# A change to a kernel

A Trainium2 kernel in raw Bass. Each change is traced through the code before it is run; then its result is given, and at the end why.

## The inputs

From the reference program:

~~~python
kernel_name = 'mk_macaron_d1_jaxref_r8_190ac3'
~~~

The reference program's inputs, by name, type and shape:

~~~text
L0_attn_queries: float32 [16, 256, 128]
L0_attn_keys: float32 [1, 512, 128]
L0_attn_values: float32 [1, 512, 128]
L0_attn_Wq_w: float32 [128, 128]
L0_attn_Wq_b: float32 [128]
L0_attn_Wk_w: float32 [128, 128]
L0_attn_Wk_b: float32 [128]
L0_attn_Wv_w: float32 [128, 128]
L0_attn_Wv_b: float32 [128]
L0_ffn_ln_scale: float32 [128]
L0_ffn_ln_bias: float32 [128]
L0_ffn_gate_w: float32 [8, 128]
L0_ffn_Wg: float32 [8, 128, 256]
L0_ffn_Wu: float32 [8, 128, 256]
L0_ffn_Wd: float32 [8, 256, 128]
L0_ffn_sWg: float32 [128, 256]
L0_ffn_sWu: float32 [128, 256]
L0_ffn_sWd: float32 [256, 128]
~~~

## The kernel

This version passes the check below. Parts that the changes do not touch are left out, as marked.

~~~python
from contextlib import ExitStack
import numpy as np
import concourse.bass as bass
from concourse import mybir
F32 = mybir.dt.float32
F32R = mybir.dt.float32r
ALU = mybir.AluOpType
ACT = mybir.ActivationFunctionType
AX = mybir.AxisListType
P = 128
NB, S, H = 16, 256, 128
KEYS, NH, DH = 512, 16, 8
NE, TOPK, INTER = 8, 2, 256
LN_EPS, TOPK_EPS = 1e-5, 1e-5
GT = 4
GTOK = GT * P
NG = NB * S // GTOK
EXP = NE + 1
STEPS = 2 * EXP
KB = KEYS // P
HI, HJ = 4, 4
WCOLS = 2 * INTER + 2 * H
LAG = 3
PRE = 6
RAW = 3
QROWS = 96
LN_VAR = 7
RT, RT_SILU = 27, 7
RING_KINDS = ("S", "PROJ", "YT", "MT")
IN_C, IN_K = 7 * 16, 8 * 16
POOL_SETS = 8
PLACED = 16 * 16
def build(nc, d):
    with ExitStack() as ctx:
        def sb(name, shape, dt=F32):
            return ctx.enter_context(nc.sbuf_tensor(name, shape, dt))
        def sem(name):
            return ctx.enter_context(nc.semaphore(name))
        psum = ctx.enter_context(nc.psum_tensor("psum", [P, 8, 512], F32))
        x = sb("x", [P, NG, GTOK])
        ident = sb("ident", [P, P])
# ... lines 42 to 48 left out
        stats = sb("stats", [P, GT, 6])
# ... lines 50 to 54 left out
        zT = sb("zT", [P, GTOK])
# ... lines 56 to 64 left out
        ones = sb("ones", [P, P])
# ... lines 66 to 87 left out
        wk = sb("wk", [P, HI, QROWS])
        wvT = sb("wvT", [P, H])
        bq = sb("bq", [QROWS, HI])
        bk = sb("bk", [QROWS, HI])
        bv = sb("bv", [P, H])
        head_ind = sb("head_ind", [P, HJ])
        q_stack = sb("q_stack", [P, HI, GTOK], F32R)
        k_parts = q_stack
        yT_hi, yT_lo = zT_hi[:, 0, :], zT_lo[:, 0, :]
        q_fp = sb("q_fp", [QROWS, 2, GTOK])
        neg_max = sb("neg_max", [P, 2, GT, HJ])
        max_stage = sb("max_stage", [P, GT, P], F32R)
        probs = sb("probs", [P, 2, HJ, GTOK])
        k_fp, keysT, valuesT = probs[0:QROWS, 0, :, :], probs[:, 1, 0, :], probs[:, 1, 1, :]
        v_fp = probs[:, 1, 2, :].rearrange("p (k c) -> p k c", k=KB)
        wq_raw = probs[:, 1, 3, 0:HI * QROWS].rearrange("p (i c) -> p i c", i=HI)
        acc_a, acc_b, num, den = (staging[:, n * GTOK:(n + 1) * GTOK] for n in range(4))
        rden = out_T[:]
        in_c, in_k = sem("in_consts"), sem("in_attention")
# ... lines 107 to 111 left out
        k_ready, k_rounded, k_split, k_stacked = sem("k_ready"), sem("k_rounded"), sem("k_split"), sem("k_stacked")
# ... lines 113 to 119 left out
        gate_ready, up_ready, bc_ready, down_done = sem("gate_ready"), sem("up_ready"), sem("bc_ready"), sem("down_done")
        silu_ready, up_used, h_ready = sem("silu_ready"), sem("up_used"), sem("h_ready")
        hi_ready, lo_ready = sem("hi_ready"), sem("lo_ready")
        out_copied, out_turned, x_updated = sem("out_copied"), sem("out_turned"), sem("x_updated")
        s_filled, s_freed = sem("s_filled"), sem("s_freed")
        m_filled, m_freed = sem("m_filled"), sem("m_freed")
        q_rounded, q_ready = sem("q_rounded"), sem("q_ready")
        y_rounded, y_split, y_added = sem("y_rounded"), sem("y_split"), sem("y_added")
        max_hi, max_lo = sem("max_hi"), sem("max_lo")
        av_done, acc_copied, placed = sem("av_done"), sem("acc_copied"), sem("placed")
        recip_done, att_done, x_attended = sem("recip_done"), sem("att_done"), sem("x_attended")
        stored = sem("stored")
        G_BANK, U_BANK, BC_BANK, OUT_BANK, Z_BANK, R_BANK = (0, 1), (2, 3), 4, 5, 6, 7
        S_BANK, A_BANK, B_BANK, M_BANK = (0, 2), 4, 5, (6, 7)
        KP_BANK, VP_BANK, GS_BANK = (0, 1, 2, 3), 4, 5
        def bank(b, rows=P):
            return psum[0:rows, b, :]
        def of_group(buf, g):
            return buf[:, bass.ds(g, 1), :].rearrange("p a n -> p (a n)")
        block = ctx.enter_context(nc.Block())
        def ffn_windows(eng, window):
            window(0, 0, PRE, False)
            with eng.Fori(0, NG - 1) as g:
                window(g, PRE, PRE + STEPS, False)
            window(NG - 1, PRE, STEPS, True)
        def group_step(g, k):
            return (g + 1, k - STEPS) if k >= STEPS else (g, k)
        AT_STATS, AT_NORM, AT_STATS2, AT_TURN, AT_COPY, AT_SPLIT, AT_LOGITS = 6, 7, 8, 8, 9, 10, 10
        AT_ROUTE = {11: 0, 12: 1, 14: 2, 15: 3, 16: 4, 17: 5}
        AT_ROUTE_SILU, AT_ROUTE_TURN, AT_ROUTE_COPY = 13, 18, 19
        AT_OUT, AT_OUT_TURN, AT_UPDATE = STEPS + LAG, STEPS + LAG + 1, STEPS + LAG + 2
        def att_events(k, last):
            dg, r = divmod(k, HI * KB)
            i, kb = divmod(r, KB)
            u = HI * dg + i
            ahead = u + (2 if kb == KB - 1 else 1)
            def maxima(j):
                return [] if last and ahead >= HI else [("M", ahead, (kb + 1) % GT, j)]
            out = maxima(0) + [("S", u, kb, 0)] + maxima(1) + [("S", u, kb, 1)] + maxima(2) + [("AV", k - 1)] + maxima(3)
            if kb == 0 and not (last and u + 2 >= HI):
                out += [("PROJ", u + 2)]
            if i == 1 and not last:
                out += {1: [("LN", dg + 1)], 2: [("YT", dg + 1, 0), ("YT", dg + 1, 1)]}.get(kb, [])
            if kb == KB - 1 and not (last and u + 1 >= HI):
                out += [("MT", u + 1)]
            if kb == 0 and i in (0, 2):
                out += [("EVAC", 2 * dg + i // 2 - 1)]
            if kb == KB - 1 and i == 0:
                out += [("POST", dg - 1)]
            return out
        def number(events, start):
            out = []
            for ev in events:
                out.append((*ev, start) if ev[0] in RING_KINDS else ev)
                start += ev[0] in RING_KINDS
            return out
        STEP0 = KB
        EARLY_USES = 4
        first_maxima = [("M", 0, qt, j) for qt in range(GT) for j in range(HJ)]
        beside = {6: [("LN", 0)], 8: [("YT", 0, 0), ("YT", 0, 1)], 10: [("PROJ", 0)], 12: [("PROJ", 1)]}
        beside.update({k: first_maxima[2 * (k - 13):2 * (k - 12)] for k in range(13, STEPS)})
        opening = first_maxima[2 * (STEPS - 13):] + [("MT", 0)] + [("M", 1, 0, j) for j in range(HJ)]
        opening += [e for k in range(STEP0) for e in att_events(k, False)
                    if not (e[0] in ("AV", "EVAC", "POST") and e[1] < 0)]
        RING0 = EARLY_USES + sum(e[0] in RING_KINDS for e in opening)
        opening = number(opening, EARLY_USES - RING0)
        uses = -RING0
        for k, events in beside.items():
            beside[k] = number(events, uses)
            uses += sum(e[0] in RING_KINDS for e in events)
        middle = number([e for k in range(STEP0, STEP0 + HI * KB) for e in att_events(k, False)], 0)
        RING = sum(e[0] in RING_KINDS for e in middle)
        final = [e for k in range(STEP0, HI * KB) for e in att_events(k, True)]
# ... lines 193 to 196 left out
        RING_END = sum(e[0] in RING_KINDS for e in final)
        assert RING % 2 == 0
        def ring_uses(events):
            mt, sc = {}, {}
            for ev in opening + (events if events is not opening else []):
                if ev[0] == "MT":
                    mt[ev[1]] = ev[-1]
                if ev[0] == "S" and ev[3] == 1:
                    sc[ev[1] * KB + ev[2]] = ev[-1]
            return mt, sc
        def ring_bank(use):
            if use < EARLY_USES - RING0:
                return (Z_BANK, R_BANK)[(RING0 + use) % 2]
            return S_BANK[(RING0 + use) % 2]
        def att_windows(eng, window):
            window(0, opening)
            with eng.Fori(0, NG - 1) as g:
                window(g, middle)
            window(NG - 1, final)
        @block.sync
        def _(sp):
            def load_x(g):
                sp.dma_start(x[:, g, :].rearrange("p (b n) -> p b n", b=2),
                             d["x"][2 * g:2 * g + 2].rearrange("b (p t) f -> p b (t f)", t=2)).then_inc(in_x[g], 16)
            def load_expert(e):
                if e >= RAW:
                    sp.wait_ge(w_split, e - RAW + 1)
                wg, wu, wd = (d["sWg"], d["sWu"], d["sWd"]) if e == 0 else (d["Wg"][e - 1], d["Wu"][e - 1], d["Wd"][e - 1])
                r = e % RAW
                sp.dma_start(w_raw[:, r, 0:INTER], wg).then_inc(in_w[r], 16)
                sp.dma_start(w_raw[:, r, INTER:2 * INTER], wu).then_inc(in_w[r], 16)
                sp.dma_start(w_raw[:, r, 2 * INTER:].rearrange("p (i n) -> p i n", i=2),
                             wd.rearrange("(i p) n -> p i n", i=2)).then_inc(in_w[r], 16)
            load_x(0)
            for to, of in ((ident[:], "c_ident"), (expert_ind[:], "c_expert"), (lower[:].rearrange("p e f -> p (e f)"), "c_lower"),
                           (head_ind[:], "c_head"), (gate_t[:], "gate_t"), (ln_scale[:], "ln_scale"), (ln_bias[:], "ln_bias")):
                sp.dma_start(to, d[of]).then_inc(in_c, 16)
            for e in range(EXP):
                load_expert(e)
                if e == RAW - 1:
                    load_x(1)
            for g in range(2, NG):
                load_x(g)
            half = 2 * DH
            def place(g):
                sp.wait_ge(acc_copied, 2 * g + 2)
                sp.wait_ge(att_done, g)
                for to, of, t0, f0 in ((num, acc_a, 0, 0), (num, acc_b, half, 0), (den, acc_a, 0, half), (den, acc_b, half, half)):
                    for j in range(HJ):
                        sp.dma_start(to[32 * j + t0:32 * j + t0 + half, :],
                                     of[32 * j + f0:32 * j + f0 + half, :]).then_inc(placed, 16)
            with sp.Fori(0, NG) as g:
                place(g)
            with sp.Fori(0, NG) as g:
                sp.wait_ge(x_updated, g + (NG + 1))
                for b in range(2):
                    sp.dma_start(d["out"][bass.ds(2 * g + b, 1)].rearrange("b (p t) f -> (b p) (t f)", t=2),
                                 x[:, bass.ds(g, 1), b * S:(b + 1) * S].rearrange("p a n -> p (a n)")).then_inc(stored, 16)
            sp.wait_ge(stored, 16 * NB)
        @block.tensor
        def _(pe):
            mm = nc.tensor.matmul
            def three(out, w, wl, m, ml, start, stop):
                mm(out, w, m, start=start, stop=False)
                mm(out, w, ml, start=False, stop=False)
                return mm(out, wl, m, start=False, stop=stop)
            def turn(out, in_):
                return nc.tensor.transpose(out, in_, ident[:])
# ... lines 265 to 269 left out
            def ffn(ph):
                base, groups = ph * NG * STEPS, ph * NG
                def prep_z(g):
                    pe.wait_ge(ln_done, g + 2 * groups + 1)
                    if not (isinstance(g, int) and g == 0):
                        pe.wait_ge(x_updated, g + groups - 1)
                    for t in range(GT):
                        last = turn(psum[:, Z_BANK, t * P:(t + 1) * P], z[:, t, :])
                    last.then_inc(z_turned, 1)
                def prep_logits(g):
                    pe.wait_ge(z_copied, g + groups + 1)
                    pe.wait_ge(route_copied, g + groups)
                    for t in range(GT):
                        last = mm(psum[:, R_BANK, t * NE:(t + 1) * NE], zT[:, t * P:(t + 1) * P], gate_s[:, 0, :],
                                  start=True, stop=True)
                    last.then_inc(logits_ready, 1)
                def turn_route(g):
                    pe.wait_ge(rt_step, g * RT + (groups * RT + RT))
                    for t in range(GT):
                        last = turn(psum[:, R_BANK, t * P:(t + 1) * P], route[:, t, :].bitcast(F32))
                    last.then_inc(route_turned, 1)
# ... lines 291 to 309 left out
                def down(g, s):
                    n = g * STEPS + (s + base)
                    e, i = divmod(s, 2)
                    pe.wait_ge(lo_ready, n + 1)
                    if s == 0:
                        pe.wait_ge(out_copied, g + groups)
                    if ph == 1 and isinstance(g, int) and g == 0 and s == 0:
                        pe.wait_ge(acc_copied, 2 * NG)
                    c = 2 * INTER + i * H
                    three(bank(OUT_BANK), w_hi[:, e, c:c + H], w_lo[:, e, c:c + H], h_hi[:, s % LAG, :],
                          h_lo[:, s % LAG, :], s == 0, s == STEPS - 1).then_inc(down_done, 1)
                def broadcast(g, s):
                    e = s // 2 - 1
                    if ph == 0 and e == 0:
                        pe.wait_ge(sel_set, 1)
                    if e == 0:
                        pe.wait_ge(route_copied, g + groups + 1)
                    pe.wait_ge(h_ready, g * (2 * NE) + (groups * 2 * NE + 2 * e))
                    mm(bank(BC_BANK), expert_sel[:, e, :], of_group(route_T, g % 2),
                       start=True, stop=True).then_inc(bc_ready, 1)
                def finish(g, last_group):
                    pe.wait_ge(out_copied, g + groups + 1)
                    if last_group:
                        pe.wait_ge(h_ready, (groups + NG) * 2 * NE)
                    else:
                        pe.wait_ge(z_copied, g + groups + 2)
                    for t in range(GT):
                        last = turn(psum[:, BC_BANK if last_group else Z_BANK, t * P:(t + 1) * P], out_T[:, t * P:(t + 1) * P])
                    last.then_inc(out_turned, 1)
# ... lines 339 to 365 left out
                def run():
                    if ph == 1:
                        pe.wait_ge(s_freed, RING * (NG - 1) + RING0 + RING_END)
                    ffn_windows(pe, window)
                return {"turn": lambda: prep_z(0), "logits": lambda: prep_logits(0), "run": run}
            first, second = ffn(0), ffn(1)
            def attend(g0, events):
                mt_use, s_use = ring_uses(events)
                def claim(use):
                    if use >= 2 - RING0:
                        pe.wait_ge(s_freed, g0 * RING + (RING0 + use - 1))
                    return ring_bank(use)
                for ev in events:
# ... lines 379 to 383 left out
                    if kind == "S":
                        _, u, kb, jp, _ = ev
                        i = u % HI
                        if kb == 0 and jp == 0:
                            pe.wait_ge(s_freed, g0 * RING + (RING0 + mt_use[u] + 1))
                        b = claim(use)
                        for j in (2 * jp, 2 * jp + 1):
# ... lines 391 to 393 left out
                    elif kind == "M":
                        _, u, qt, j = ev
                        i = u % HI
                        if qt == 0 and j == 0:
                            pe.wait_ge(q_ready, g0 * HI + (u + 1))
                        r = 16 * u + 4 * qt + j
                        if r == 0:
# ... lines 401 to 414 left out
                    elif kind == "YT":
                        _, dg, half, _ = ev
                        pe.wait_ge(ln_done, g0 + (dg + NG + 1))
                        b = claim(use)
                        for t in range(2):
# ... lines 420 to 430 left out
                    elif kind == "AV":
                        k = ev[1]
                        dg, r = divmod(k, HI * KB)
                        i, kb = divmod(r, KB)
                        pe.wait_ge(s_freed, g0 * RING + (RING0 + s_use[k] + 1))
                        if isinstance(g0, int) and g0 == 0 and k == 0:
                            pe.wait_ge(x_updated, NG)
                            pe.wait_ge(v_padded, HI)
                        if kb == 0 and i % 2 == 0 and 2 * dg + i // 2 - 1 >= 0:
                            pe.wait_ge(acc_copied, g0 * 2 + (2 * dg + i // 2 - 1))
                        for j in range(HJ):
                            last = mm(psum[32 * j:32 * j + 32, A_BANK if i < 2 else B_BANK, :],
                                      v_pad[:, kb, i, j, :], probs[:, kb % 2, j, :],
                                      start=(i % 2 == 0 and kb == 0), stop=(i % 2 == 1 and kb == KB - 1))
                        last.then_inc(av_done, 1)
            first["turn"]()
            first["logits"]()
            pe.wait_ge(in_k, IN_K)
            for i in range(HI):
                mm(bank(KP_BANK[i], QROWS), wk[:, i, :], keysT, start=True, stop=True).then_inc(k_projected, 1)
            for kb in range(KB):
                last = mm(psum[:, VP_BANK, kb * H:(kb + 1) * H], valuesT[:, kb * P:(kb + 1) * P], wvT[:],
# ... lines 453 to 462 left out
        def _(act):
            for to, of in ((wk[:].rearrange("p i c -> p (i c)"), "wk"), (keysT, "keysT"), (wvT[:], "wvT"), (valuesT, "valuesT"),
                           (wq_raw.rearrange("p i c -> p (i c)"), "wq"), (bq[:], "bq"), (bk[:], "bk"), (bv[:], "bv")):
                act.dma_start(to, d[of]).then_inc(in_k, 16)
            def round_expert(e):
                act.wait_ge(in_w[e % RAW], 48 * (e // RAW + 1))
                nc.scalar.copy(w_hi[:, e, :], w_raw[:, e % RAW, :]).then_inc(w_rounded, 1)
            def ffn(ph):
                base, groups = ph * NG * STEPS, ph * NG
                def copy_z(g):
                    act.wait_ge(z_turned, g + groups + 1)
                    act.wait_ge(z_split, g + groups)
                    act.wait_ge(logits_ready, g + groups)
                    if ph == 1:
                        act.wait_ge(y_split, NG)
                    nc.scalar.copy(zT[:], bank(Z_BANK)).then_inc(z_copied, 1)
                def route_silu(g):
                    act.wait_ge(rt_step, g * RT + (groups * RT + RT_SILU))
                    nc.scalar.activation(r_silu[:], r_c[:], ACT.Silu).then_inc(rt_silu, 1)
                def copy_route(g):
                    act.wait_ge(route_turned, g + groups + 1)
                    nc.scalar.copy(of_group(route_T, g % 2), bank(R_BANK)).then_inc(route_copied, 1)
                def copy_out(g):
                    act.wait_ge(down_done, g * STEPS + (base + STEPS))
                    act.wait_ge(out_turned, g + groups)
                    nc.scalar.copy(out_T[:], bank(OUT_BANK)).then_inc(out_copied, 1)
                def gates(g, s):
                    n = g * STEPS + (s + base)
                    act.wait_ge(gate_ready, n + 1)
                    if not (ph == 0 and isinstance(g, int) and g == 0 and s < 2):
                        act.wait_ge(up_used, n - 1)
                    nc.scalar.activation(silu[:, s % 2, :], bank(G_BANK[s % 2]), ACT.Silu).then_inc(silu_ready, 1)
                def round_h(g, s):
                    n = g * STEPS + (s + base)
                    if s < 2:
                        act.wait_ge(up_used, n + 1)
                    else:
                        act.wait_ge(h_ready, g * (2 * NE) + (groups * 2 * NE + s - 1))
                    if not (ph == 0 and isinstance(g, int) and g == 0 and s < LAG):
                        act.wait_ge(down_done, n - (LAG - 1))
                    nc.scalar.copy(h_hi[:, s % LAG, :], h[:, s % LAG, :]).then_inc(hi_ready, 1)
                def window(g, k0, k1, last):
                    for k in range(k0, k1):
                        if last and ph == 0:
                            attend(0, beside.get(k - 1, []))
                            if 7 <= k < 7 + HJ:
                                j = k - 7
                                act.wait_ge(k_split, HI + 1)
                                nc.scalar.activation(k_stack[:, :, j, :], k_parts[:].bitcast(F32), ACT.Copy,
                                                     scale=head_ind[:, j:j + 1]).then_inc(k_stacked, 1)
                        if k == AT_OUT:
                            copy_out(g)
# ... lines 515 to 525 left out
                        if ph == 0 and k == PRE - 1:
                            act.wait_ge(v_ready, 1)
                            act.wait_ge(pool_set, POOL_SETS)
                            v_heads = v_fp.rearrange("p k (j i c) -> p k i j c", i=HI, j=HJ)
                            for i in range(HI):
                                c = DH * (i % 2)
                                nc.scalar.activation(v_pad[:, :, i, :, c:c + DH], v_heads[:, :, i, :, :],
                                                     ACT.Relu).then_inc(v_padded, 1)
                        if not last:
                            if k == AT_COPY:
# ... lines 536 to 545 left out
            def attend(g0, events):
                for ev in events:
# ... lines 548 to 550 left out
                    if kind in RING_KINDS:
                        act.wait_ge(s_filled, g0 * RING + (RING0 + use + 1))
                        b = ring_bank(use)
                    if kind == "S":
                        _, u, kb, jp, _ = ev
                        k = u * KB + kb
                        if k >= 2 and jp == 0:
                            act.wait_ge(av_done, g0 * 16 + (k - 1))
                        nc.scalar.activation(probs[:, kb % 2, 2 * jp:2 * jp + 2, :], psum[:, b:b + 2, :], ACT.Exp,
                                             scale=float(DH) ** -0.5).then_inc(s_freed, 1)
                    elif kind == "PROJ":
                        u = ev[1]
                        if u >= 2:
                            act.wait_ge(q_ready, g0 * HI + (u - 1))
                        nc.scalar.activation(q_fp[:, u % 2, :], bank(b, QROWS), ACT.Relu,
                                             bias=bq[:, u % HI:u % HI + 1]).then_inc(s_freed, 1)
                    elif kind == "YT":
                        _, dg, half, _ = ev
                        act.wait_ge(y_split, g0 + dg)
                        nc.scalar.copy(zT[:, 2 * half * P:2 * (half + 1) * P], psum[:, b, 0:2 * P]).then_inc(s_freed, 1)
                    elif kind == "MT":
                        nc.scalar.copy(q_stack[QROWS:P, ev[1] % HI, :], psum[QROWS:P, b, :]).then_inc(s_freed, 1)
                    elif kind == "EVAC":
                        n = ev[1]
                        act.wait_ge(av_done, g0 * 16 + 8 * (n + 1))
                        act.wait_ge(placed, g0 * PLACED + PLACED * (n // 2))
                        nc.scalar.copy(acc_b if n % 2 else acc_a, bank(B_BANK if n % 2 else A_BANK)).then_inc(acc_copied, 1)
            round_expert(0)
            first["copy"]()
            for e in range(1, RAW):
                round_expert(e)
            act.wait_ge(in_k, IN_K)
            for i in range(HI):
                act.wait_ge(k_projected, i + 1)
                nc.scalar.activation(k_fp[:, i, :], bank(KP_BANK[i], QROWS), ACT.Relu, bias=bk[:, i:i + 1]).then_inc(k_ready, 1)
                nc.scalar.activation(k_parts[0:QROWS, i, :], bank(KP_BANK[i], QROWS), ACT.Relu, bias=bk[:, i:i + 1]).then_inc(k_ready, 1)
            first["run"]()
            att_windows(act, attend)
            second["run"]()
        @block.vector
        def _(dve):
            tt, ts = nc.vector.tensor_tensor, nc.vector.tensor_scalar
            stt, cp = nc.vector.scalar_tensor_tensor, nc.vector.tensor_copy
            def spread(v, n):
                return v.unsqueeze(2).broadcast_to([P, GT, n])
            nc.vector.memset(ones[:], 1.0).then_inc(ones_set, 1)
            dve.wait_ge(in_c, IN_C)
            ts(gate_s[:, 0, :], gate_t[:], ln_scale[:], None, ALU.mult).then_inc(gates_scaled, 1)
            ts(gate_s[:, 1, :], gate_t[:], ln_bias[:], None, ALU.mult).then_inc(gates_scaled, 1)
            def moments(n, rows, stat_sem, var_sem, mean_out):
                for t in range(GT):
                    nc.vector.bn_stats(stats[:, t, :], rows[:, t * H:(t + 1) * H]).then_inc(stat_sem, 1)
                dve.wait_ge(stat_sem, n * GT + GT)
                mean_e, mean_o, m2_e, m2_o = (stats[:, :, c] for c in (1, 4, 2, 5))
                total, apart, apart2, m2, var = (ln_tmp[:, c, :] for c in range(5))
                tt(total, mean_e, mean_o, ALU.add).then_inc(var_sem, 1)
                tt(apart, mean_e, mean_o, ALU.subtract).then_inc(var_sem, 1)
                tt(m2, m2_e, m2_o, ALU.add).then_inc(var_sem, 1)
                dve.wait_ge(var_sem, n * LN_VAR + 3)
                ts(mean_out[:], total, 0.5, None, ALU.mult).then_inc(var_sem, 1)
                stt(out=apart2, in0=apart, scalar=0.25, in1=apart, op0=ALU.mult, op1=ALU.mult).then_inc(var_sem, 1)
                ts(var, m2, 1.0 / H, LN_EPS, ALU.mult, ALU.add).then_inc(var_sem, 1)
                dve.wait_ge(var_sem, n * LN_VAR + 6)
                tt(var_eps[:], var, apart2, ALU.add).then_inc(var_sem, 1)
            def norm_stats(n, g):
                moments(n, of_group(x, g), ln_stat, ln_var, mean)
            def norm(n, g):
                dve.wait_ge(ln_rstd, n + 1)
                for t in range(GT):
                    last = ts(z[:, t, :], of_group(x, g)[:, t * H:(t + 1) * H], mean[:, t:t + 1], rstd[:, t:t + 1],
                              ALU.subtract, ALU.mult)
                last.then_inc(ln_done, 1)
            def ffn(ph):
                base, groups = ph * NG * STEPS, ph * NG
                def prep_stats(g):
                    if ph == 0 and isinstance(g, int):
                        dve.wait_ge(in_x[g], 16)
                    if ph == 1:
                        dve.wait_ge(x_attended, 2 * g + 2)
                    norm_stats(g + 2 * groups, g)
                def prep_norm(g):
                    dve.wait_ge(z_turned, g + groups)
                    if ph == 1:
                        dve.wait_ge(y_added, NG)
                    norm(g + 2 * groups, g)
                def prep_stats2(g):
                    dve.wait_ge(ln_done, g + (2 * groups + 1))
                    moments(g + groups, z[:].rearrange("p t f -> p (t f)"), ln_stat2, ln_var2, mean2)
                def prep_round(g):
                    dve.wait_ge(z_copied, g + groups + 1)
                    cp(of_group(zT_hi, g % 2), zT[:]).then_inc(z_rounded, 1)
                def prep_route(g, part):
                    n = g + groups
                    def done(ins):
                        ins.then_inc(rt_step, 1)
                    def after(step):
                        dve.wait_ge(rt_step, n * RT + step)
# ... lines 648 to 712 left out
                def product(g, s):
# ... lines 714 to 718 left out
                    if s < 2:
                        tt(h[:, s % LAG, :], silu[:, s % 2, :], bank(U_BANK[s % 2]), ALU.mult).then_inc(up_used, 1)
                    else:
                        dve.wait_ge(h_ready, g * (2 * NE) + (groups * 2 * NE + s - 2))
                        tt(act_up[:], silu[:, s % 2, :], bank(U_BANK[s % 2]), ALU.mult).then_inc(up_used, 1)
                        dve.wait_ge(bc_ready, g * NE + (groups * NE + s // 2))
                        dve.wait_ge(up_used, n + 1)
                        tt(h[:, s % LAG, :], act_up[:], bank(BC_BANK), ALU.mult).then_inc(h_ready, 1)
                def update(g, last_group):
                    dve.wait_ge(out_turned, g + groups + 1)
                    stt(out=of_group(x, g), in0=bank(BC_BANK if last_group else Z_BANK), scalar=0.5, in1=of_group(x, g),
                        op0=ALU.mult, op1=ALU.add).then_inc(x_updated, 1)
                def window(g, k0, k1, last):
                    for k in range(k0, k1):
# ... lines 733 to 735 left out
                        if k < 2:
                            prep_route(g, 2 * k + 2)
                            prep_route(g, 2 * k + 3)
                        if ph == 0 and k < PRE:
                            split_expert(RAW + k)
                        if ph == 0 and k == PRE - 1:
                            for x_g in range(1, NG):
                                dve.wait_ge(in_x[x_g], 16)
                            keys_values()
                        if ph == 1 and k == PRE - 1:
                            post(NG - 1)
                        if not last:
                            if k == AT_STATS:
                                prep_stats(g + 1)
                            if k == AT_NORM:
                                prep_norm(g + 1)
                            if k == AT_STATS2:
                                prep_stats2(g + 1)
                            if k == AT_SPLIT:
# ... lines 755 to 763 left out
                def open_route():
                    prep_route(0, 0)
                    prep_route(0, 1)
                return {"stats": lambda: prep_stats(0), "norm": lambda: prep_norm(0), "stats2": lambda: prep_stats2(0),
                        "split": lambda: prep_round(0), "route": open_route, "run": lambda: ffn_windows(dve, window)}
            first, second = ffn(0), ffn(1)
            def split_expert(e):
                dve.wait_ge(w_rounded, e + 1)
                tt(w_lo[:, e, :], w_raw[:, e % RAW, :], w_hi[:, e, :].bitcast(F32), ALU.subtract).then_inc(w_split, 1)
            def keys_values():
                nc.vector.memset(k_parts[QROWS:P, :, :].bitcast(F32), 1.0).then_inc(k_split, 1)
                for i in range(HI):
                    dve.wait_ge(k_ready, 2 * i + 2)
                    tt(k_parts[32:64, i, :], k_fp[32:64, i, :], k_parts[32:64, i, :].bitcast(F32), ALU.subtract).then_inc(k_split, 1)
            def post(g):
                dve.wait_ge(placed, g * PLACED + PLACED)
                nc.vector.reciprocal(rden, den).then_inc(recip_done, 1)
                dve.wait_ge(recip_done, g + 1)
                tt(num, num, rden, ALU.mult).then_inc(att_done, 1)
                dve.wait_ge(att_done, g + 1)
                dve.wait_ge(y_added, g + 1)
                for t in range(2):
                    xs = of_group(x, g).rearrange("p (b k t) -> p b k t", b=2, t=2)[:, :, :, t]
                    tt(xs, xs, num.rearrange("p (b t k) -> p b t k", b=2, t=2)[:, :, t, :], ALU.add).then_inc(x_attended, 1)
            first["stats"]()
            first["norm"]()
            for e in range(NE):
                last = ts(expert_sel[:, e, :], ones[:], expert_ind[:, e:e + 1], None, ALU.mult)
            last.then_inc(sel_set, 1)
            dve.wait_ge(gates_summed, 1)
            cp(gate_sum[:].rearrange("p a e -> p (a e)"), psum[:, GS_BANK, 0:2 * NE]).then_inc(sums_read, 1)
            first["stats2"]()
            split_expert(0)
# ... lines 797 to 806 left out
            dve.wait_ge(wq_rounded, 1)
            tt(wq_lo[:], wq_raw, wq_hi[:].bitcast(F32), ALU.subtract).then_inc(wq_split, 1)
            def attend(g0, events):
                mt_use, _ = ring_uses(events)
                for ev in events:
# ... lines 812 to 814 left out
                    if kind == "M":
# ... lines 816 to 818 left out
                                                negate=True).then_inc(m_freed, 1)
                        if qt == GT - 1 and j == HJ - 1:
                            dve.wait_ge(m_freed, g0 * 64 + 16 * (u + 1))
                            if u >= 1:
                                dve.wait_ge(s_filled, g0 * RING + (RING0 + mt_use[u - 1] + 1))
                            cp(max_stage[:, :, QROWS:QROWS + HJ], neg_max[:, u % 2]).then_inc(max_hi, 1)
                            dve.wait_ge(max_hi, g0 * HI + (u + 1))
                            tt(max_stage[:, :, QROWS + HJ:QROWS + 2 * HJ], neg_max[:, u % 2],
                               max_stage[:, :, QROWS:QROWS + HJ].bitcast(F32), ALU.subtract).then_inc(max_lo, 1)
                    elif kind == "LN":
                        g = g0 + ev[1]
                        norm_stats(g + NG, g)
                        dve.wait_ge(y_added, g)
                        norm(g + NG, g)
                    elif kind == "POST":
                        post(g0 + ev[1])
            first["run"]()
            att_windows(dve, attend)
            second["run"]()
        @block.gpsimd
        def _(pool):
            nc.gpsimd.memset(minus_half[:], -0.5).then_inc(pool_set, 1)
            nc.gpsimd.memset(route[:].bitcast(F32), 0.0).then_inc(pool_set, 1)
            nc.gpsimd.memset(max_stage[:].bitcast(F32), 0.0).then_inc(pool_set, 1)
            nc.gpsimd.memset(v_pad[:], 0.0).then_inc(pool_set, 1)
            pool.wait_ge(pool_set, 4)
            for i in range(HI):
                c = 2 * DH + DH * (i % 2)
                nc.gpsimd.memset(v_pad[:, :, i, :, c:c + DH], 1.0).then_inc(pool_set, 1)
            pool.wait_ge(pool_set, POOL_SETS)
            def one_of(rows):
                return ones[0:rows, 0:1].broadcast_to([rows, GTOK])
            def inverse_root(n, var_sem, out, out_sem):
                pool.wait_ge(var_sem, n * LN_VAR + LN_VAR)
                nc.gpsimd.tensor_tensor(out[:], var_eps[:], minus_half[:], ALU.pow).then_inc(out_sem, 1)
            def ffn(ph):
                base, groups = ph * NG * STEPS, ph * NG
                def prep_stats(g):
                    inverse_root(g + 2 * groups, ln_var, rstd, ln_rstd)
                def prep_norm(g):
                    inverse_root(g + groups, ln_var2, rstd2, ln_rstd2)
                def prep_split(g):
                    pool.wait_ge(z_rounded, g + groups + 1)
                    nc.gpsimd.tensor_tensor(of_group(zT_lo, g % 2), zT[:], of_group(zT_hi, g % 2).bitcast(F32),
                                            ALU.subtract).then_inc(z_split, 1)
                def split_h(g, s):
                    n = g * STEPS + (s + base)
                    pool.wait_ge(hi_ready, n + 1)
                    nc.gpsimd.tensor_tensor(h_lo[:, s % LAG, :], h[:, s % LAG, :], h_hi[:, s % LAG, :].bitcast(F32),
                                            ALU.subtract).then_inc(lo_ready, 1)
                def window(g, k0, k1, last):
                    for k in range(k0, k1):
# ... lines 871 to 883 left out
                        if ph == 0:
                            attend(0, beside.get(STEPS - 1, []))
                return {"stats": lambda: prep_stats(0), "stats2": lambda: prep_norm(0), "split": lambda: prep_split(0),
                        "run": lambda: ffn_windows(pool, window)}
            first, second = ffn(0), ffn(1)
            def attend(g0, events):
                for ev in events:
                    kind, use = ev[0], ev[-1]
                    if kind == "NEXT" and ev[1] in second:
                        if ev[1] == "stats":
                            pool.wait_ge(q_ready, NG * HI)
                        second[ev[1]]()
                    if kind == "LN":
                        if ev[1]:
                            pool.wait_ge(q_ready, g0 * HI + HI)
                        inverse_root(g0 + (ev[1] + NG), ln_var, rstd, ln_rstd)
                    elif kind == "PROJ":
                        u = ev[1]
                        i = u % HI
                        pool.wait_ge(s_freed, g0 * RING + (RING0 + use + 1))
                        if u >= 1:
                            pool.wait_ge(q_ready, g0 * HI + u)
                        nc.gpsimd.tensor_tensor(q_stack[0:QROWS, i, :], q_fp[:, u % 2, :], one_of(QROWS), ALU.mult).then_inc(q_rounded, 1)
                        pool.wait_ge(q_rounded, g0 * HI + (u + 1))
                        nc.gpsimd.tensor_tensor(q_stack[64:96, i, :], q_fp[64:96, u % 2, :],
                                                q_stack[64:96, i, :].bitcast(F32), ALU.subtract).then_inc(q_ready, 1)
                        if use < EARLY_USES - RING0:
                            pool.wait_ge(q_ready, u + 1)
                    elif kind == "YT" and ev[2] == 1:
                        g = g0 + ev[1]
                        pool.wait_ge(s_freed, g0 * RING + (RING0 + use + 1))
                        nc.gpsimd.tensor_tensor(yT_hi, zT[:], one_of(P), ALU.mult).then_inc(y_rounded, 1)
                        pool.wait_ge(y_rounded, g + 1)
                        nc.gpsimd.tensor_tensor(yT_lo, zT[:], yT_hi.bitcast(F32), ALU.subtract).then_inc(y_split, 1)
                        nc.gpsimd.tensor_tensor(of_group(x, g), of_group(x, g), z[:].rearrange("p t f -> p (t f)"),
                                                ALU.add).then_inc(y_added, 1)
            pool.wait_ge(ones_set, 1)
            first["stats"]()
            first["stats2"]()
            first["split"]()
            first["run"]()
            att_windows(pool, attend)
            second["run"]()
def kernel(L0_attn_queries, L0_attn_keys, L0_attn_values, L0_attn_Wq_w, L0_attn_Wq_b, L0_attn_Wk_w, L0_attn_Wk_b,
# ... lines 928 to 932 left out
    def arr(a):
        return np.ascontiguousarray(np.asarray(a))
    def stack_weights(w):
        w = arr(w).T.reshape(H, HJ, HI, DH).transpose(0, 2, 1, 3).reshape(H, HI, 1, HJ * DH)
        return np.ascontiguousarray(np.repeat(w, 3, axis=2).reshape(H, HI * QROWS))
    def stack_bias(b):
        b = arr(b).reshape(HJ, HI, DH).transpose(0, 2, 1).reshape(HJ * DH, HI)
        return np.ascontiguousarray(np.tile(b, (3, 1)))
# ... lines 941 to 946 left out
    arrays = {
# ... lines 948 to 950 left out
        "bv": np.ascontiguousarray(np.tile(arr(L0_attn_Wv_b)[None, :], (P, 1))),
# ... lines 952 to 958 left out
    d = {n: nc.dram_tensor(f"in_{n}", a.shape, mybir.dt.from_np(a.dtype), kind="ExternalInput").ap() for n, a in arrays.items()}
    d["out"] = nc.dram_tensor("out_x", (NB, S, H), F32, kind="ExternalOutput").ap()
# ... lines 961 to 964 left out
~~~

## The check

Each version is built for the chip and then run in the instruction-level simulator with its race detector on. The run must end, and the outputs must be finite and agree with the reference within bounds. A version can fail by a data race, a semaphore race, a deadlock, NaN or inf, wrong values, a read of memory that it has not written, or a refusal by the build. The simulator fills memory that was never written with NaN and refuses most reads of bytes that still belong to an earlier tile.

## Change 1, to the kernel above

~~~diff
--- before.py
+++ after.py
@@ -29,7 +29,8 @@
 RING_KINDS = ("S", "PROJ", "YT", "MT")
 IN_C, IN_K = 7 * 16, 8 * 16
 POOL_SETS = 8
-PLACED = 16 * 16
+PLACED = 16 * 8
+RECIPS = 3
 def build(nc, d):
     with ExitStack() as ctx:
         def sb(name, shape, dt=F32):
@@ -126,7 +127,8 @@
         q_rounded, q_ready = sem("q_rounded"), sem("q_ready")
         y_rounded, y_split, y_added = sem("y_rounded"), sem("y_split"), sem("y_added")
         max_hi, max_lo = sem("max_hi"), sem("max_lo")
-        av_done, acc_copied, placed = sem("av_done"), sem("acc_copied"), sem("placed")
+        av_done, acc_copied = sem("av_done"), sem("acc_copied")
+        num_placed, den_placed = sem("num_placed"), sem("den_placed")
         recip_done, att_done, x_attended = sem("recip_done"), sem("att_done"), sem("x_attended")
         stored = sem("stored")
         G_BANK, U_BANK, BC_BANK, OUT_BANK, Z_BANK, R_BANK = (0, 1), (2, 3), 4, 5, 6, 7
@@ -156,16 +158,16 @@
             def maxima(j):
                 return [] if last and ahead >= HI else [("M", ahead, (kb + 1) % GT, j)]
             out = maxima(0) + [("S", u, kb, 0)] + maxima(1) + [("S", u, kb, 1)] + maxima(2) + [("AV", k - 1)] + maxima(3)
-            if kb == 0 and not (last and u + 2 >= HI):
+            if kb == (1 if i == HI - 2 else 0) and not (last and u + 2 >= HI):
                 out += [("PROJ", u + 2)]
-            if i == 1 and not last:
-                out += {1: [("LN", dg + 1)], 2: [("YT", dg + 1, 0), ("YT", dg + 1, 1)]}.get(kb, [])
+            r = k % (HI * KB)
+            if not last:
+                out += {6: [("LNS", dg + 1)], 7: [("LNN", dg + 1), ("YT", dg + 1, 0), ("YT", dg + 1, 1)]}.get(r, [])
             if kb == KB - 1 and not (last and u + 1 >= HI):
                 out += [("MT", u + 1)]
             if kb == 0 and i in (0, 2):
                 out += [("EVAC", 2 * dg + i // 2 - 1)]
-            if kb == KB - 1 and i == 0:
-                out += [("POST", dg - 1)]
+            out += [("RECIP", dg - 1, r - 2)] if 2 <= r < 2 + RECIPS else [("POST", dg - 1)] if r == 2 + RECIPS else []
             return out
         def number(events, start):
             out = []
@@ -173,14 +175,14 @@
                 out.append((*ev, start) if ev[0] in RING_KINDS else ev)
                 start += ev[0] in RING_KINDS
             return out
-        STEP0 = KB
+        STEP0 = 6
         EARLY_USES = 4
         first_maxima = [("M", 0, qt, j) for qt in range(GT) for j in range(HJ)]
-        beside = {6: [("LN", 0)], 8: [("YT", 0, 0), ("YT", 0, 1)], 10: [("PROJ", 0)], 12: [("PROJ", 1)]}
+        beside = {6: [("LNS", 0), ("LNN", 0)], 8: [("YT", 0, 0), ("YT", 0, 1)], 10: [("PROJ", 0)], 12: [("PROJ", 1)]}
         beside.update({k: first_maxima[2 * (k - 13):2 * (k - 12)] for k in range(13, STEPS)})
         opening = first_maxima[2 * (STEPS - 13):] + [("MT", 0)] + [("M", 1, 0, j) for j in range(HJ)]
         opening += [e for k in range(STEP0) for e in att_events(k, False)
-                    if not (e[0] in ("AV", "EVAC", "POST") and e[1] < 0)]
+                    if not (e[0] in ("AV", "EVAC", "RECIP", "POST") and e[1] < 0)]
         RING0 = EARLY_USES + sum(e[0] in RING_KINDS for e in opening)
         opening = number(opening, EARLY_USES - RING0)
         uses = -RING0
@@ -239,12 +241,13 @@
                 load_x(g)
             half = 2 * DH
             def place(g):
-                sp.wait_ge(acc_copied, 2 * g + 2)
                 sp.wait_ge(att_done, g)
-                for to, of, t0, f0 in ((num, acc_a, 0, 0), (num, acc_b, half, 0), (den, acc_a, 0, half), (den, acc_b, half, half)):
-                    for j in range(HJ):
-                        sp.dma_start(to[32 * j + t0:32 * j + t0 + half, :],
-                                     of[32 * j + f0:32 * j + f0 + half, :]).then_inc(placed, 16)
+                for n, of in ((0, acc_a), (1, acc_b)):
+                    sp.wait_ge(acc_copied, 2 * g + (n + 1))
+                    for to, f0, done in ((den, half, den_placed), (num, 0, num_placed)):
+                        for j in range(HJ):
+                            sp.dma_start(to[32 * j + n * half:32 * j + (n + 1) * half, :],
+                                         of[32 * j + f0:32 * j + f0 + half, :]).then_inc(done, 16)
             with sp.Fori(0, NG) as g:
                 place(g)
             with sp.Fori(0, NG) as g:
@@ -562,18 +565,23 @@
                         u = ev[1]
                         if u >= 2:
                             act.wait_ge(q_ready, g0 * HI + (u - 1))
-                        nc.scalar.activation(q_fp[:, u % 2, :], bank(b, QROWS), ACT.Relu,
-                                             bias=bq[:, u % HI:u % HI + 1]).then_inc(s_freed, 1)
+                        nc.scalar.activation(q_stack[0:QROWS, u % HI, :], bank(b, QROWS), ACT.Relu,
+                                             bias=bq[:, u % HI:u % HI + 1]).then_inc(q_rounded, 1)
+                        nc.scalar.activation(q_fp[64:96, u % 2, :], psum[64:96, b, :], ACT.Relu,
+                                             bias=bq[64:96, u % HI:u % HI + 1]).then_inc(s_freed, 1)
                     elif kind == "YT":
                         _, dg, half, _ = ev
                         act.wait_ge(y_split, g0 + dg)
-                        nc.scalar.copy(zT[:, 2 * half * P:2 * (half + 1) * P], psum[:, b, 0:2 * P]).then_inc(s_freed, 1)
+                        cols = slice(2 * half * P, 2 * (half + 1) * P)
+                        nc.scalar.copy(yT_hi[:, cols], psum[:, b, 0:2 * P]).then_inc(y_rounded, 1)
+                        nc.scalar.copy(zT[:, cols], psum[:, b, 0:2 * P]).then_inc(s_freed, 1)
                     elif kind == "MT":
                         nc.scalar.copy(q_stack[QROWS:P, ev[1] % HI, :], psum[QROWS:P, b, :]).then_inc(s_freed, 1)
                     elif kind == "EVAC":
                         n = ev[1]
                         act.wait_ge(av_done, g0 * 16 + 8 * (n + 1))
-                        act.wait_ge(placed, g0 * PLACED + PLACED * (n // 2))
+                        act.wait_ge(num_placed, g0 * PLACED + PLACED * (n // 2))
+                        act.wait_ge(den_placed, g0 * PLACED + PLACED * (n // 2))
                         nc.scalar.copy(acc_b if n % 2 else acc_a, bank(B_BANK if n % 2 else A_BANK)).then_inc(acc_copied, 1)
             round_expert(0)
             first["copy"]()
@@ -742,6 +750,8 @@
                             for x_g in range(1, NG):
                                 dve.wait_ge(in_x[x_g], 16)
                             keys_values()
+                        if ph == 1 and PRE - 1 - RECIPS <= k < PRE - 1:
+                            reciprocals(NG - 1, k - (PRE - 1 - RECIPS))
                         if ph == 1 and k == PRE - 1:
                             post(NG - 1)
                         if not last:
@@ -775,10 +785,14 @@
                 for i in range(HI):
                     dve.wait_ge(k_ready, 2 * i + 2)
                     tt(k_parts[32:64, i, :], k_fp[32:64, i, :], k_parts[32:64, i, :].bitcast(F32), ALU.subtract).then_inc(k_split, 1)
+            def reciprocals(g, part):
+                at = [GTOK * n // RECIPS // DH * DH for n in range(RECIPS + 1)]
+                a, b = at[part], at[part + 1]
+                dve.wait_ge(den_placed, g * PLACED + PLACED)
+                nc.vector.reciprocal(rden[:, a:b], den[:, a:b]).then_inc(recip_done, 1)
             def post(g):
-                dve.wait_ge(placed, g * PLACED + PLACED)
-                nc.vector.reciprocal(rden, den).then_inc(recip_done, 1)
-                dve.wait_ge(recip_done, g + 1)
+                dve.wait_ge(recip_done, g * RECIPS + RECIPS)
+                dve.wait_ge(num_placed, g * PLACED + PLACED)
                 tt(num, num, rden, ALU.mult).then_inc(att_done, 1)
                 dve.wait_ge(att_done, g + 1)
                 dve.wait_ge(y_added, g + 1)
@@ -825,11 +839,14 @@
                             dve.wait_ge(max_hi, g0 * HI + (u + 1))
                             tt(max_stage[:, :, QROWS + HJ:QROWS + 2 * HJ], neg_max[:, u % 2],
                                max_stage[:, :, QROWS:QROWS + HJ].bitcast(F32), ALU.subtract).then_inc(max_lo, 1)
-                    elif kind == "LN":
+                    elif kind == "LNS":
+                        norm_stats(g0 + (ev[1] + NG), g0 + ev[1])
+                    elif kind == "LNN":
                         g = g0 + ev[1]
-                        norm_stats(g + NG, g)
                         dve.wait_ge(y_added, g)
                         norm(g + NG, g)
+                    elif kind == "RECIP":
+                        reciprocals(g0 + ev[1], ev[2])
                     elif kind == "POST":
                         post(g0 + ev[1])
             first["run"]()
@@ -846,8 +863,6 @@
                 c = 2 * DH + DH * (i % 2)
                 nc.gpsimd.memset(v_pad[:, :, i, :, c:c + DH], 1.0).then_inc(pool_set, 1)
             pool.wait_ge(pool_set, POOL_SETS)
-            def one_of(rows):
-                return ones[0:rows, 0:1].broadcast_to([rows, GTOK])
             def inverse_root(n, var_sem, out, out_sem):
                 pool.wait_ge(var_sem, n * LN_VAR + LN_VAR)
                 nc.gpsimd.tensor_tensor(out[:], var_eps[:], minus_half[:], ALU.pow).then_inc(out_sem, 1)
@@ -893,7 +908,7 @@
                         if ev[1] == "stats":
                             pool.wait_ge(q_ready, NG * HI)
                         second[ev[1]]()
-                    if kind == "LN":
+                    if kind == "LNS":
                         if ev[1]:
                             pool.wait_ge(q_ready, g0 * HI + HI)
                         inverse_root(g0 + (ev[1] + NG), ln_var, rstd, ln_rstd)
@@ -901,10 +916,9 @@
                         u = ev[1]
                         i = u % HI
                         pool.wait_ge(s_freed, g0 * RING + (RING0 + use + 1))
+                        pool.wait_ge(q_rounded, g0 * HI + (u + 1))
                         if u >= 1:
                             pool.wait_ge(q_ready, g0 * HI + u)
-                        nc.gpsimd.tensor_tensor(q_stack[0:QROWS, i, :], q_fp[:, u % 2, :], one_of(QROWS), ALU.mult).then_inc(q_rounded, 1)
-                        pool.wait_ge(q_rounded, g0 * HI + (u + 1))
                         nc.gpsimd.tensor_tensor(q_stack[64:96, i, :], q_fp[64:96, u % 2, :],
                                                 q_stack[64:96, i, :].bitcast(F32), ALU.subtract).then_inc(q_ready, 1)
                         if use < EARLY_USES - RING0:
@@ -912,8 +926,7 @@
                     elif kind == "YT" and ev[2] == 1:
                         g = g0 + ev[1]
                         pool.wait_ge(s_freed, g0 * RING + (RING0 + use + 1))
-                        nc.gpsimd.tensor_tensor(yT_hi, zT[:], one_of(P), ALU.mult).then_inc(y_rounded, 1)
-                        pool.wait_ge(y_rounded, g + 1)
+                        pool.wait_ge(y_rounded, 2 * g + 2)
                         nc.gpsimd.tensor_tensor(yT_lo, zT[:], yT_hi.bitcast(F32), ALU.subtract).then_inc(y_split, 1)
                         nc.gpsimd.tensor_tensor(of_group(x, g), of_group(x, g), z[:].rearrange("p t f -> p (t f)"),
                                                 ALU.add).then_inc(y_added, 1)
~~~

### Trace

1. Hunks in order.
- `PLACED` 256 to 128; new `RECIPS = 3`.
- `placed` split into `num_placed`, `den_placed`.
- `att_events`: PROJ moves to kb 1 when i = 2; LN becomes LNS (r 6) and LNN, YT, YT (r 7); RECIP at r 2, 3, 4; POST at r 5.
- `STEP0` 4 to 6; `beside[6]` holds LNS, LNN; the opening filter drops RECIP with a negative group.
- `place`: waits on `acc_copied` per half; DMAs count on two semaphores.
- ACT PROJ: writes `q_stack[0:96, u%4]` directly (`q_rounded`), then `q_fp[64:96]` (`s_freed`).
- ACT YT: writes `yT_hi[:, cols]` (`y_rounded`), then `zT[:, cols]`.
- ACT EVAC waits on both placed semaphores.
- DVE: `reciprocals` in three parts, in phase 1 at k 2, 3, 4; `post` rewaited; LNS, LNN, RECIP events.
- Pool: `one_of` and two rounding ops removed; waits `q_rounded`, `y_rounded >= 2g+2`.

2. Event indices. In `att_events`, `dg, r = divmod(k, 16)`, and the new `r = k % 16` is the same value. Opening is k 0..5, middle k 6..21, final k 6..15. In the middle, k 18, 19, 20 give RECIP(0, 0..2) and k 21 gives POST(0), relative to g0. Groups 0..6 are thus posted in the loop. Final has no r in 2..5, so group 7 comes from phase 1: `PRE - 1 - RECIPS` = 2, k 2, 3, 4 then `post(7)` at k 5. Later windows start at k = PRE = 6 and never repeat this. Each group gets three reciprocals and one post. RING per window: 32 S, 4 PROJ, 2 YT, 4 MT = 42, even, and the assert holds. Lines 193 to 196, which extend `final`, are left out.

3. `reciprocals`: `at` = 0, 512//3//8·8 = 168, 1024//3//8·8 = 336, 512. The parts cover 0:512. `post` waits `recip_done >= 3g+3`, which needs all three. `rden` overwrite for group g+1 against post(g)'s read: `dve.wait_ge(att_done, g + 1)` in post(g) comes earlier on DVE and closes it.

4. Placed counts. Per group: 2 halves × 4 DMAs × 16 = 128 on each semaphore, equal to PLACED. Can a wait be met by the next group's increments? place(g+1) issues only after `sp.wait_ge(att_done, g+1)`, which follows DVE's waits for `den_placed` and `num_placed >= 128(g+1)`. EVAC n waits 128·(g0 + n//2), the full total of the earlier groups. Own-group DMAs for half 0 need `acc_copied >= 2g+1`, that EVAC itself. For half 1, own-group increments of half 0 are issued after `att_done >= g`, when the threshold is already reached. Thresholds always sit at a settled total.

5. Cycle through `place`? Group 0: EVAC 0 at k 8, EVAC 1 at k 16, RECIP at k 18 waits for 128. EVAC 2 sits at k 8 of the next window and waits for group 0's 128, issued after EVAC 1. place(1) needs `att_done >= 1` from POST at k 21. All waits point backwards.

6. ACT's new write to `q_stack[0:96, u%4]`. The earlier readers are the M and S matmuls of unit u−4. PROJ u sits at unit u−2; the S matmuls of u−4 came earlier in the ring, and ACT waits `s_filled` for later uses. The Trainium skill (TensorE: Matmul & The Clock Gate) states matmuls complete in program order, so the M reads are done too. Pool's subtract on unit u−4: `act.wait_ge(q_ready, g0*HI + u − 1)` covers units up to u−2. Pool reads after `q_rounded >= 4g0+u+1` and `s_freed`. For u 0 and 1, `q_stack` aliases `k_parts`, read by ACT at k 7..10 of the last window with `k_stacked` increments. PROJ 0 runs at k 11 (`beside.get(k-1)`), on the same engine, behind `s_filled` for a PE matmul. Is that PE matmul after `k_stacked`? The PE PROJ lines are left out. Formerly pool wrote after `s_freed` from a later ACT op, which ordered it. Now the order is read-then-write on one engine. The skill's warning concerns same-engine read-after-write; on write-after-read the Trainium skill does not say. This stays open as a minor point.

7. `q_fp` rows 0:64 are no longer written; the printed reader takes only `q_fp[64:96]`. Operands `psum[64:96]`, `bq[64:96]` and the output all start at partition 64. ACT writing F32R `q_stack` from PSUM has the form of the `k_parts` activation. Two ACT reads of one bank come from a single engine, and `s_freed` rides on the second.

8. ACT's new write to `yT_hi = zT_hi[:, 0, :]`. Earlier readers: pool's `yT_lo` subtract of group g−1, covered by `act.wait_ge(y_split, g0 + dg)`; and PE's PROJ matmuls, four per group. The last PROJ of group dg is u+2 = 4dg+3, at i 1, kb 0, r 4. YT(dg+1) is at r 7, later in the ring, so `s_filled` for the YT use implies that PROJ finished. The first PROJ of the next group moved from r 8 to r 9, after YT. Its wait on `y_split` is in left-out lines.

9. The first YT, at `beside[8]` in the last window of phase 0. Who else reads `zT_hi[:, 0]`? The FFN alternates `of_group(zT_hi, g % 2)`. Group 7 uses slot 1; group 6 used slot 0, with gate matmuls that precede PE's YT transposes in PE order, so `s_filled` covers them. Pool's `prep_split(6)` read slot 0 and incremented `z_split`; `copy_z(7)` on ACT waits `z_split >= 7`, earlier in ACT's stream. DVE's `prep_round(6)` write precedes `z_rounded`, which that split waited on. `zT` at this point keeps its previous ordering. Slot 0 is free.

10. `y_rounded` now counts two per group, both from ACT; pool waits 2g+2 at half 1, and `s_freed` for that use follows both `zT` copies. `yT_hi` is fully written before the subtract.

11. LNS and LNN split. LNS(dg+1) at r 6 writes `stats`, `mean`, `var_eps` from `x[g+1]`. Pool waits `q_ready >= 4g0+4`; PROJ 3 at r 4 is the last pool op, so the value is exact, in the opening for g0 = 0. LNN waits `y_added >= g` before writing `z`; PE's earlier YT reads of `z` lie behind `s_freed`, then `y_added`. Is `mean` safe against the previous norm's reads? `moments` writes it after waits on its own semaphores, later DVE instructions, with post and M waits between. Deadlock check at r 7: PE YT waits `ln_done` after M ops that DVE handles before LNN in the same list; DVE's MT-related wait at r 6 needs `s_filled` for MT(1) at r 3. No cycle.

12. POST(g) waits `y_added >= g+1`, from YT(g), done a window earlier. PROJ at r 9 gives unit 4, whose first M has `ahead = 4` at r 11, after it.

13. Weighing. Counts agree, and no certain fault shows in the printed lines. The riskiest new accesses are ACT's writes to `yT_hi`, closed by `act.wait_ge(y_split, g0 + dg)` with `s_filled`, and to `q_stack` over `k_parts`, which rests on same-engine order. A data race there is the main remaining possibility. The version is expected to pass.

Verdict before the run: it passes the check (chance of passing: 66 in 100).

### Result

The version failed with a data race.

~~~text
RaceCondition: Single-core race (core 0)
WRITE(q_stack) without proper synchronization with prior op READ(q_stack) which is Activation instruction #339, but this WRITE is only synchronized with Activation instructions through #337.
Prior Instruction I-2761 : ACT Activation wait:S[k_split]>=5 out=[dt.float32r@k_stack_set+1536:[[8192, 128], [2048, 4], [1, 512]]] in=[dt.float32@q_stack_set:[[2048, 128], [1, 2048]], 0, dt.float32@head_ind_set+3:[[4, 128], [1, 1]], 0] func=ActivationFunctionType.Copy  update:S[k_stacked]++1
Current Instruction I-2769 : ACT Activation wait:S[s_filled]>=3 out=[dt.float32r@q_stack_set:[[2048, 96], [1, 512]]] in=[dt.float32@psum_set+3072:[[4096, 96], [1, 512]], dt.float32@bq_set:[[4, 96], [1, 1]], 1, 0] func=ActivationFunctionType.Relu  update:S[q_rounded]++1
~~~

## Trying a fix

Step 6 named this and left it open. `k_stack_set+1536` is the j = 3 read, ACT #339; `s_filled>=3` and `bq_set` column 0 mark PROJ 0's write, ordered only through #337. ACT must first wait for all HJ `k_stacked` increments. Later PROJ writes inherit that wait.

~~~diff
--- before.py
+++ after.py
@@ -564,4 +564,6 @@
                     elif kind == "PROJ":
                         u = ev[1]
+                        if u == 0:
+                            act.wait_ge(k_stacked, HJ)
                         if u >= 2:
                             act.wait_ge(q_ready, g0 * HI + (u - 1))
~~~

The four `k_stacked` increments come from k 7 to 10, and PROJ 0 follows at k 11 in the same ACT stream, so the wait can be met and covers every read of `k_parts`. In the loop u is 4 or more, so the wait is emitted once. The later q_stack and q_fp reuse is ordered through `q_ready` and `s_filled`. The remaining risk is a second race hidden behind the first, likely around `yT_hi` or the split placement counts. Chance of passing: 82 in 100.

The patched version failed with a data race.

~~~text
RaceCondition: Serialization hazard (Pool instruction with Q7 core 4 reading SBUF partitions 64-79 then Pool instruction with Q7 core 0 reading SBUF partitions 64-79): the earlier instruction is Pool instruction #176 and engine Pool is only synchronized with Pool instructions through #173 when the current instruction issues; two Q7 cores both reading, or both writing, the same 16 SBUF partitions at the same time can corrupt data and hang the Pool engine (seen on trn2 hardware). Make the Pool engine wait for the earlier instruction's completion before it issues the current one.
Earlier instruction:
I-5709 :  PL TensorTensor wait:S[hi_ready]>=136 out=[dt.float32r@h_lo_set:[[1536, 128], [1, 512]]] in=[dt.float32@h_set:[[1536, 128], [1, 512]], dt.float32@h_hi_set:[[1536, 128], [1, 512]]] op=AluOpType.subtract  update:S[lo_ready]++1
Current instruction:
[cut]
~~~

### A second try, on top of the first

The `q_stack` race no longer shows; another fault it hid does. Pool #176 is `split_h` for s = 9 of group 7 (`hi_ready>=136`), where core 4 reads partitions 64-79; the wait covers only #173. The current instruction is cut; likely it is the early PROJ subtract on `q_stack[64:96]`, whose core 0 reads those partitions. The removed `q_rounded` op ran on Pool from partition 0, and waiting for it covered all earlier Pool work; now ACT raises `q_rounded`. The repair must supply that order: a wait for the last `split_h` issued, its count recorded because the window's order is left out. The same slip stands in the loop: PROJ 4 at r 9 follows the `y_added` operation of r 7, so it needs a `y_added` wait.

~~~diff
--- before.py
+++ after.py
@@ -866,4 +866,5 @@
                 nc.gpsimd.memset(v_pad[:, :, i, :, c:c + DH], 1.0).then_inc(pool_set, 1)
             pool.wait_ge(pool_set, POOL_SETS)
+            last_split = [0]
             def inverse_root(n, var_sem, out, out_sem):
                 pool.wait_ge(var_sem, n * LN_VAR + LN_VAR)
@@ -882,4 +883,5 @@
                     n = g * STEPS + (s + base)
                     pool.wait_ge(hi_ready, n + 1)
+                    last_split[0] = n + 1
                     nc.gpsimd.tensor_tensor(h_lo[:, s % LAG, :], h[:, s % LAG, :], h_hi[:, s % LAG, :].bitcast(F32),
                                             ALU.subtract).then_inc(lo_ready, 1)
@@ -920,4 +922,7 @@
                         pool.wait_ge(s_freed, g0 * RING + (RING0 + use + 1))
                         pool.wait_ge(q_rounded, g0 * HI + (u + 1))
+                        pool.wait_ge(y_added, g0 + (u // HI + 1))
+                        if u < HI:
+                            pool.wait_ge(lo_ready, last_split[0])
                         if u >= 1:
                             pool.wait_ge(q_ready, g0 * HI + u)
~~~

Each new wait counts Pool instructions already issued, so neither can deadlock. Units below 4 occur only in the unrolled last window and the opening, where the recorded count is an integer. `y_added` reaches g0 + 1 before units 0 to 3 and g0 + 2 before units 4 to 7. In the reverse direction, the early `q_ready` wait, the one at LNS and the one at NEXT `stats` already cover the change of mapping. The risk is a left-out Pool operation or a further hidden race. Chance of passing: 82 in 100.

The patched version passed the check.

The check passes, so both reported faults are gone; the patched version was not run on a chip. The patch cures them with completion waits and keeps the change. It gives up overlap on Pool between the last `split_h` and an early subtract. For units 2 and 3 the `lo_ready` wait is likely spare, since `s_freed` leads back to that work. No run tested the `y_added` wait alone, so its need is not proven.

## Why change 1 failed

The rule of the first fault comes from the message: for the race detector, queue order on ACT alone does not order a write after an earlier read, so a wait or an explicit drain must. Before the change, Pool wrote `q_stack` after an `s_freed` count raised by a later ACT instruction. Harm on a chip from that pair is not settled (not run).

The second rule is Pool's: a completion wait or an explicit drain must stand between two instructions in which different Q7 cores read, or write, the same 16 partitions. The cores are counted from the operand's start partition. The message reports corruption and hangs from this on trn2 hardware, and the Trainium skill (GPSIMD Engine Reference) states that consecutive Pool instructions are no barrier between cores. The old rounding operation and Pool's wait for it had supplied that order as a by-product. Once ACT did the rounding, the same wait no longer spoke of Pool's own work. The second message is cut before its current instruction. That this is an early PROJ subtract is read from the code, and the pass with the waits placed before that subtract bears it out.

The trace in hindsight. Step 6 found the first pair and then set it aside: "Now the order is read-then-write on one engine... This stays open as a minor point." Step 13 named the write over `k_parts` as resting "on same-engine order" and still forecast a pass, though it kept a data race as "the main remaining possibility".

The printed code showed the gap. Step 6 itself noted that the old write after `s_freed` had been ordered. The new branch has only the `s_filled` wait for u = 0 and 1, and no printed line waits on `k_stacked`. The kernel waits on an engine's own semaphores elsewhere, as in `pool.wait_ge(pool_set, 4)` and `dve.wait_ge(att_done, g + 1)`. A lost edge with no printed replacement should have ranked as the forecast fault.

The trace missed the second fault. Step 1 listed "two rounding ops removed", and step 6 followed only the data of `q_stack`. Neither asked what the old wait on `q_rounded` had ordered among Pool's own instructions, while the subtract starts at partition 64 and `split_h` at partition 0. The placement counts and event indices hold on recount.

To carry over. When a change moves a write onto the engine that last read an aliased buffer (`k_parts = q_stack`), find the semaphore that ordered the old write and check that a semaphore, directly or through another engine, or an explicit drain still orders the new write after the read has completed. The race detector did not accept ACT queue order for this write-after-read. Check also the engine that the work leaves: a wait such as the one on `q_rounded` may have ordered that engine's own instructions, which matters on Pool where different start partitions make different cores read, or write, the same 16 partitions.
